# A change to a kernel

A Trainium2 kernel in raw Bass. Each change is traced through the code before it is run; then its result is given, and at the end why.

## The inputs

From the reference program:

~~~python
kernel_name = 'mk_gnn_resnorm_d2_gnn_r16_c14c93'
~~~

The reference program's inputs, by name, type and shape:

~~~text
x: float32 [6250, 16]
src: int32 [200000]
dst: int32 [200000]
edge_attr_16: float32 [200000, 16]
edge_attr_8: float32 [200000, 8]
node_vec1: float32 [6250, 1]
L0_gnn_W_msg_tp: float32 [16, 8, 16]
L0_gnn_W_msg_lin: float32 [16, 16]
L0_gnn_W_upd_tp: float32 [16, 16, 16]
L0_gnn_W_upd_lin: float32 [16, 16]
L1_gnn_W_msg: float32 [16, 256]
L1_gnn_b_msg: float32 [256]
L1_gnn_W_attn: float32 [16, 256]
L1_gnn_b_attn: float32 [256]
~~~

## The kernel

This version passes the check below. Parts that the changes do not touch are left out, as marked.

~~~python
from contextlib import ExitStack
import concourse.bass as bass
from concourse import mybir
F32 = mybir.dt.float32
F16 = mybir.dt.float16
BF16 = mybir.dt.bfloat16
I32 = mybir.dt.int32
ALU = mybir.AluOpType
ACT = mybir.ActivationFunctionType
AX = mybir.AxisListType.X
N = 6250
E = 200000
D = 16
DE = 8
# ... lines 15 to 21 stand in the diff
NG = NB * LO
NPAD = NB * 128 * LO
HIP = NB * 128
C = D * D
HEAD, TAIL = NPAD, NPAD + 128
ROWS = NPAD + 256
SKIP = ROWS
BIG = 1.0e38
SMP = 4
SBL = CH // SMP
TN = N // P
RN = 17
GP = 128
NT = 240
U = 8
MW = 12
KS = 99
EW = 51
HI3, MID2, LOW1, ONE1 = 0, 3 * D, 5 * D, 6 * D
assert GP * NT * J >= E + (J - 1) * N and NT % U == 0
# ... lines 42 to 45 left out
CUT = 512
# ... lines 47 to 51 left out
PAY_STEP = TOTAL_STEP + 6
FILL_STEP = PAY_STEP + 5
OVER_STEP = FILL_STEP + 2
KEY_STEP = OVER_STEP + 1 + 4 + 3 + 1 + 2 + 2
GROUP_STEPS = KEY_STEP + 5
def gnn(nc, x, src, dst, ea16, ea8, node_vec1, Wmt, Wml, Wut, Wul, Wm, bm, Wa, ba, out):
    ctx = ExitStack()
    with ctx:
        def sb(name, shape, dt=F32):
            return ctx.enter_context(nc.sbuf_tensor(name, shape, dt))
        def sem(name):
            return ctx.enter_context(nc.semaphore(name))
# ... lines 64 to 70 stand in the diff
        ident = sb("ident", [128, 128])
        ones = sb("ones", [128, 128])
        iota_i = sb("iota_i", [128, HI + 16], I32)
        iota_hi = sb("iota_hi", [128, HI], F16)
        iota_lo = sb("iota_lo", [128, LO])
        iota_p = sb("iota_p", [128, 3])
        xa = sb("xa", [128, NB, LO, D])
        y = sb("y", [128, NB, LO, D])
        yc = sb("yc", [128, NB, LO, D])
        stat = sb("stat", [128, 3, NG])
        w0 = sb("w0", [128, DE * D])
        wu = sb("wu", [128, C])
        wlin = sb("wlin", [128, 128])
        wul = sb("wul", [128, 128])
        w1 = sb("w1", [D + 1, D, 2, D])
        w1p = sb("w1p", [D + 1, 3, 2 * C], BF16)
        w1r = sb("w1r", [D + 1, 2 * C])
        w99 = sb("w99", [KS, 2 * C], BF16)
        identb = sb("identb", [128, 128], BF16)
        ends = sb("ends", [GP, 8])
# ... lines 91 to 96 stand in the diff
        xt_copied = sem("xt_copied")
        b_made = sem("b_made")
        b_copied = sem("b_copied")
        btab_out = [sem(f"btab_out{h}") for h in range(2)]
        table_cleared = sem("table_cleared")
        zero_made = sem("zero_made")
        x1_out = sem("x1_out")
        out_out = sem("out_out")
        with ExitStack() as st:
# ... lines 106 to 114 stand in the diff
            srow = tsb("srow", [P, P * SMP])
            junk = tsb("junk", [P, 2, P * SMP])
            fone = tsb("fone", [P, P * SMP])
            node = tsb("node", [P, TN + 1])
            iota_n = tsb("iota_n", [128, TN + 1 + NT], I32)
            cnt = tsb("cnt", [P, 2, TN + 1])
            blkf = tsb("blkf", [P, TN + 1])
            blki = tsb("blki", [P, TN + 1], I32)
            near = tsb("near", [P, 2, RN, SBL], I32)
            first = tsb("first", [P, TN + 1])
            ngi = tsb("ngi", [P, TN], I32)
            ngf = tsb("ngf", [P, 4, TN])
            pay = tsb("pay", [P, TN, 4])
            gidx = tsb("gidx", [P, TN], I32)
# ... lines 129 to 140 left out
            pg = st.enter_context(nc.psum_tensor("pg", [128, 2, CUT], F32))
            g_step = sem("group_step")
            near_in = [sem(f"near_in{c}") for c in range(SEARCHES)]
            gtab_set = sem("gtab_set")
            gtab_out = sem("gtab_out")
            gtab_in = sem("gtab_in")
            g_pe = sem("group_pe")
            w_step = sem("w_step")
            w99_in = sem("w99_in")
            bst = tsb("bst", [128, 2, LO, DE * D])
            pt = st.enter_context(nc.psum_tensor("pt", [128, 2, CUT], F32))
            pb = st.enter_context(nc.psum_tensor("pb", [128, 2, 2, CUT], F32))
            blk0 = m0[:, :, :].rearrange("p b (a j) -> p a b j", a=4)
            bj = lambda t: t[:, :].rearrange("p (b j) -> p b j", j=J)
# ... lines 155 to 162 stand in the diff
                nfull = FULL * 128 * LO
                sp.dma_start(xa[:, 0:FULL, :, :].rearrange("p b l c -> p b (l c)"),
                             x[0:nfull, :].rearrange("(b p l) c -> p b (l c)", p=128, l=LO)).then_inc(inputs_in, 16)
                sp.dma_start(xa[0:REST, FULL, :, :].rearrange("p l c -> p (l c)"),
                             x[nfull:nfull + REST * LO, :].rearrange("(p l) c -> p (l c)", l=LO)).then_inc(inputs_in, 16)
                sp.dma_start(xa[REST:REST + 1, FULL, 0:LAST, :].rearrange("p l c -> p (l c)"),
                             x[N - LAST:N, :].rearrange("(p l) c -> p (l c)", l=LAST)).then_inc(inputs_in, 16)
                sp.dma_start(w0[0:D, :], Wmt.rearrange("i j h -> i (j h)")).then_inc(inputs_in, 16)
                sp.dma_start(wu[0:D, :], Wut.rearrange("i h k -> i (h k)")).then_inc(inputs_in, 16)
                for l in range(LO):
                    s = slice(l * D, (l + 1) * D)
                    sp.dma_start(wlin[s, s], Wml).then_inc(inputs_in, 16)
                    sp.dma_start(wul[s, s], Wul).then_inc(inputs_in, 16)
# ... lines 176 to 182 stand in the diff
                    sp.dma_start(btab[b * 128 * LO:(b + 1) * 128 * LO, :].rearrange("(p l) c -> p (l c)", l=LO),
                                 bst[:, b % 2, :, :].rearrange("p l c -> p (l c)")).then_inc(btab_out[b % 2], 16)
                for h in range(2):
                    sp.wait_ge(btab_out[h], 16 * ((NB + 1 - h) // 2))
                sp.wait_ge(gtab_out, 16 * TN)
                sp.dma_start(gt[:, :, :].rearrange("p t c -> p (t c)"),
                             gtab.rearrange("(p t) c -> p (t c)", p=GP)).then_inc(gtab_in, 16)
                sp.wait_ge(w_step, 5)
                for n, part in enumerate((0, 1, 2, 0, 1, 0)):
                    sp.dma_start(w99[n * D:(n + 1) * D, :], w1p[0:D, part, :]).then_inc(w99_in, 16)
                for n in range(3):
                    sp.dma_start(w99[6 * D + n:6 * D + n + 1, :], w1p[D:D + 1, n, :]).then_inc(w99_in, 16)
# ... lines 195 to 200 left out
            def _(g):
                g.iota(iota_i[:, 0:HI], [[1, HI]], base=0, channel_multiplier=0).then_inc(consts_made, 1)
                g.iota(iota_i[:, HI:HI + 1], [[1, 1]], base=HEAD, channel_multiplier=1).then_inc(consts_made, 1)
# ... lines 204 to 223 left out
                for c in range(SEARCHES):
                    g.wait_ge(g_step, KNOWN_STEP[c] if c < 2 else BLOCK_STEP + (c - 1) * RN)
                    for i in range(RN):
                        n = c * RN + i
                        g.indirect_dma_start(near[:, c % 2, i, :], None, dst.rearrange("(b e) -> b e", e=SBL),
                                             bass.IndirectOffsetOnAxis(ap=blki[:, n:n + 1], axis=0)).then_inc(near_in[c], 16)
                g.wait_ge(g_step, PAY_STEP)
                g.wait_ge(gtab_set, 16)
                for n in range(TN):
                    g.indirect_dma_start(gtab, bass.IndirectOffsetOnAxis(ap=gidx[:, n:n + 1], axis=0), pay[:, n, :], None,
                                         bounds_check=GP * NT - 1, oob_is_err=False).then_inc(gtab_out, 16)
            @block.vector
            def _(v):
                v.wait_ge(consts_made, 7)
# ... lines 238 to 247 stand in the diff
                    ins.then_inc(g_step, 1)
                    v.wait_ge(g_step, count[0])
                def note(ins):
# ... lines 251 to 257 stand in the diff
                link(v.tensor_tensor(smpd[:, :, :], ident[0:P, 0:P].unsqueeze(2).to_broadcast([P, P, SMP]),
                                     smp[:, :].unsqueeze(1).to_broadcast([P, P, SMP]), ALU.mult))
                assert count[0] == SAMPLE_STEP
                v.wait_ge(g_pe, 1)
                link(v.tensor_copy(srow[:, :], pg[0:P, 0, 0:P * SMP]))
                for c in range(SEARCHES):
                    for n in range(c * RN, (c + 1) * RN):
                        if n >= 2:
                            v.wait_ge(g_step, count[0] - 1)
                        note(v.scalar_tensor_tensor(out=junk[:, n % 2, :], in0=srow[:, :], scalar=node[:, n:n + 1],
                                                    in1=fone[:, :], op0=ALU.is_lt, op1=ALU.mult,
                                                    accum_out=cnt[:, 0, n:n + 1]))
# ... lines 270 to 273 left out
                    assert count[0] == KNOWN_STEP[c]
                assert count[0] == BLOCK_STEP
                for n in range(TN + 1):
# ... lines 277 to 279 left out
                    note(v.scalar_tensor_tensor(out=junk[:, n % 2, 0:SBL], in0=near[:, n // RN % 2, n % RN, :], scalar=node[:, n:n + 1],
                                                in1=fone[:, 0:SBL], op0=ALU.is_lt, op1=ALU.mult,
                                                accum_out=cnt[:, 1, n:n + 1]))
                v.wait_ge(g_step, count[0])
                link(v.scalar_tensor_tensor(out=first[:, :], in0=blkf[:, :], scalar=float(SBL), in1=cnt[:, 1, :],
                                            op0=ALU.mult, op1=ALU.add))
                deg, num, run, has = (ngf[:, i, :] for i in range(4))
                link(v.tensor_tensor(deg, first[:, 1:], first[:, 0:TN], ALU.subtract))
# ... lines 288 to 293 left out
                assert count[0] == TOTAL_STEP
# ... lines 295 to 298 left out
                v.tensor_copy(pay[:, :, 0], first[:, 0:TN])
                v.tensor_copy(pay[:, :, 1], node[:, 0:TN])
                v.tensor_copy(pay[:, :, 2], first[:, 1:])
# ... lines 302 to 304 left out
                link(v.tensor_tensor(deg, deg, has, ALU.mult))
                link(v.tensor_scalar(gidx[:, :], deg, skip, None, ALU.add))
                assert count[0] == PAY_STEP
# ... lines 308 to 323 left out
                assert count[0] == FILL_STEP
# ... lines 325 to 328 left out
                assert count[0] == OVER_STEP
# ... lines 330 to 336 left out
                mask = lambda lo, n: m1[:, :, lo:lo + n].bitcast(F32)
                link(v.tensor_tensor(aa, grp[:, :], gfirst, ALU.subtract))
                link(v.scalar_tensor_tensor(out=aa, in0=aa, scalar=float(J), in1=begin, op0=ALU.mult, op1=ALU.add))
                link(v.tensor_scalar(lowest, aa, float(E - J), None, ALU.min))
# ... lines 341 to 343 left out
                slot = iota_lo[:, 0:J].unsqueeze(1).to_broadcast([GP, NT, J])
                v.tensor_tensor(va[:, :, :], slot, d1.unsqueeze(2).to_broadcast([GP, NT, J]), ALU.is_ge)
                link(v.tensor_tensor(vb[:, :, :], slot, d2.unsqueeze(2).to_broadcast([GP, NT, J]), ALU.is_lt))
                link(v.tensor_tensor(va[:, :, :], va[:, :, :], vb[:, :, :], ALU.mult))
                v.tensor_scalar(mask(3, J), va[:, :, :], 3 * BIG, -3 * BIG, ALU.mult, ALU.add)
                v.memset(tb[:, 0:1], 1.0)
                link(v.tensor_tensor(tb[:, 1:NT], nd[:, 1:NT], nd[:, 0:NT - 1], ALU.not_equal))
                v.tensor_scalar(mask(2, 1)[:, :, 0], tb[:, :], -BIG, None, ALU.mult)
# ... lines 352 to 354 left out
                v.tensor_scalar(ends[:, 3:4], nd[:, 0:1], -1.0, iota_p[:, 0:1], ALU.mult, ALU.add)
                v.tensor_scalar(iota_p[:, 1:2], iota_p[:, 0:1], 128.0, None, ALU.add)
                link(v.tensor_scalar(d1, nd, nd[:, 0:1], None, ALU.is_equal))
                assert count[0] == KEY_STEP
                link(v.scalar_tensor_tensor(out=d1, in0=d1, scalar=ends[:, 3:4], in1=nd, op0=ALU.mult, op1=ALU.add))
                link(v.tensor_scalar(d1, d1, -float(SKIP), None, ALU.add))
                v.tensor_tensor(d2[:, 0:NT - 1], d1[:, 0:NT - 1], tb[:, 1:NT], ALU.mult)
# ... lines 362 to 366 left out
                assert count[0] == GROUP_STEPS, count[0]
            @block.tensor
            def _(pe):
                pe.wait_ge(consts_made, 8)
                pe.wait_ge(g_step, SAMPLE_STEP)
                pe.matmul(pg[:, 0, 0:P * SMP], ones[0:P, :], smpd[:, :, :].rearrange("q p a -> q (p a)"),
# ... lines 373 to 386 left out
                    for r in range(4):
                        ins = pe.matmul(pb[:, (s // 2) % 2, s % 2, r * 128:(r + 1) * 128], xt[:, 4 * s + r, :], w0[:, :],
                                        start=True, stop=True)
                    ins.then_inc(b_made, 1)
                pe.wait_ge(g_step, TOTAL_STEP)
                pe.matmul(pg[:, 1, 0:1], tri[0:P, :], ngf[:, 2, TN - 1:TN], start=True, stop=True).then_inc(g_pe, 1)
                pe.wait_ge(g_step, FILL_STEP)
                pe.transpose(pg[0:4, 0, 0:128], prep[:, :], ident[:, :]).then_inc(g_pe, 1)
                pe.wait_ge(g_step, OVER_STEP)
                pe.transpose(pg[:, 1, 0:4], pre[:, 1, :], ident[0:4, 0:4]).then_inc(g_pe, 1)
                pe.wait_ge(g_step, KEY_STEP)
# ... lines 398 to 404 stand in the diff
                    act.wait_ge(xt_made, s + 1)
                    act.copy(xt[0:D, 4 * s:4 * s + 4, :].rearrange("c g n -> c (g n)"), pt[0:D, s % 2, :]).then_inc(xt_copied, 1)
                for s in range(NG // 4):
                    act.wait_ge(b_made, s + 1)
                    if s >= 4:
                        act.wait_ge(btab_out[(s // 2) % 2], 16 * (s // 4))
                    act.copy(bst[:, (s // 2) % 2, (s % 2) * 4:(s % 2) * 4 + 4, :].rearrange("p l c -> p (l c)"),
                             pb[:, (s // 2) % 2, s % 2, :]).then_inc(b_copied, 1)
        aggt = sb("aggt", [128, HIP])
# ... lines 414 to 439 stand in the diff
            features_in = [sem(f"l0_features_in{h}") for h in range(2)]
            src_kept = sem("l0_src_kept")
            ones_made = sem("l0_ones_made")
            high_split = sem("l0_high_split")
            rest_split = sem("l0_rest_split")
            mid_split = sem("l0_mid_split")
            low_split = sem("l0_low_split")
            join_out = [sem(f"l0_join_out{h}") for h in range(2)]
            z_done = sem("l0_z_done")
            msg_done = sem("l0_msg_done")
            hilo_done = sem("l0_hilo_done")
# ... lines 451 to 454 left out
            ohl_done = sem("l0_ohl_done")
            ohx_done = sem("l0_ohx_done")
            rows_made = sem("rows_made")
            stt_done = sem("l0_stt_done")
            ohh_done = sem("l0_ohh_done")
            used = sem("l0_used")
            zeroed = sem("l0_zeroed")
            summed = sem("l0_summed")
            agg_copied = sem("agg_copied")
            block = st.enter_context(nc.Block())
            def split(h, lo, hi):
                return joined[:, h, :, 0:EW - 1].bitcast(BF16)[:, :, lo:hi]
            @block.sync
            def _(sp):
# ... lines 469 to 479 stand in the diff
                    load_features(k + 2, h)
# ... lines 481 to 488 stand in the diff
                    sp.wait_ge(hilo_done, k + 1)
                    sp.nop(nofuse=True)
                    sp.wait_ge(src_kept, k + 1)
                    sp.nop(nofuse=True)
                    load(k + 2, h)
                def next_pair(t):
                    for h in range(2):
                        loads_after(2 * t + h, h)
                        features_after(2 * t + h - 1, 1 - h)
                        store(2 * t + h - 1, 1 - h)
                for h in range(2):
# ... lines 500 to 504 left out
                per = NPAD // 128
                view = rtab[0:NPAD, :].rearrange("(p r) c -> p (r c)", p=128)
                loads_after(0, 0)
                loads_after(1, 1)
                features_after(0, 0)
                store(0, 0)
                with sp.Fori(1, per + 1) as t:
                    next_pair(t)
                    sp.dma_start(view[:, bass.ds(t * 3 * C - 3 * C, 3 * C)], zrow[:, :]).then_inc(table_cleared, 16)
                with sp.Fori(per + 1, NBLK // 2 - 1) as t:
                    next_pair(t)
                features_after(NBLK - 3, (NBLK - 3) % 2)
# ... lines 517 to 528 stand in the diff
                    for i in range(J):
                        g.indirect_dma_start(bg[:, h, i, :], None, btab,
                                             bass.IndirectOffsetOnAxis(ap=mt[:, h, 0, i:i + 1], axis=0)).then_inc(gathered[h], 16)
                g.memset(zrow[:, :], 0.0).then_inc(rows_made, 1)
                g.wait_ge(rows_made, 1)
                g.memset(zrow[:, C:3 * C].rearrange("p (i a o) -> p i a o", i=D, a=2)[:, :, 0, :], 1.0).then_inc(rows_made, 1)
                g.memset(hrow[:, 0:C], -BIG).then_inc(rows_made, 1)
                g.memset(hrow[:, C:3 * C], 0.0).then_inc(rows_made, 1)
                gather(0, 0, 0)
                gather(1, 1, 0)
                with g.Fori(1, NBLK // 2) as t:
                    for h in range(2):
                        gather(2 * t + h, h, t)
            @block.vector
            def _(v):
                v.memset(zb[:, :], 0.0).then_inc(zeroed, 1)
                for h in range(2):
                    v.memset(split(h, ONE1, 2 * (EW - 1)), 1.0).then_inc(ones_made, 1)
                v.sem_inc(used, 2)
                def rest_of(k, h):
                    v.wait_ge(high_split, k + 1)
                    v.tensor_tensor(rest[:, h, :, :], e16[:, h, :, :], split(h, HI3, HI3 + D), ALU.subtract).then_inc(rest_split, 1)
                def lowest_of(k, h):
                    v.wait_ge(mid_split, k + 1)
                    v.tensor_tensor(split(h, LOW1, LOW1 + D), rest[:, h, :, :], split(h, MID2, MID2 + D), ALU.subtract).then_inc(low_split, 1)
# ... lines 554 to 574 stand in the diff
                            v.tensor_copy(s2[:, h, :, :], res[:, h, :, :]).then_inc(s2_done, 1)
                        if i == 2:
                            v.wait_ge(s2_done, k + 1)
                            v.tensor_tensor(s3[:, h, :, :], res[:, h, :, :], s2[:, h, :, :], ALU.subtract).then_inc(s3_done, 1)
                            lowest_of(k, h)
                        if i == 1:
                            v.wait_ge(ohx_done, k + 1)
                        if i in (3, 4, 5):
                            part = (s1, s2, s3)[i - 3]
# ... lines 584 to 590 stand in the diff
                    messages(2 * t + 1, 1, t)
                    stationaries(2 * t, 0)
                    messages(2 * t + 2, 0, t + 1)
                    stationaries(2 * t + 1, 1)
                messages(0, 0, 0)
                with v.Fori(0, NBLK // 2 - 1) as t:
                    pair(t)
                messages(NBLK - 1, 1, NBLK // 2 - 1)
                stationaries(NBLK - 2, 0)
                stationaries(NBLK - 1, 1)
                v.memset(aggt[:, HI:HIP], 0.0)
                v.wait_ge(summed, 1)
                v.tensor_copy(aggt[:, 0:CUT], pagg[:, 0, :]).then_inc(agg_copied, 1)
                v.tensor_copy(aggt[:, CUT:HI], pagg[:, 1, 0:HI - CUT]).then_inc(agg_copied, 1)
# ... lines 605 to 629 stand in the diff
                pe.matmul(pagg[:, 0, :], zb[:, 0:128], zb[:, :], start=True, stop=False, skip_group_check=True)
                pe.matmul(pagg[:, 1, 0:HI - CUT], zb[:, 0:128], zb[:, 0:HI - CUT], start=True, stop=False, skip_group_check=True)
                with pe.Fori(0, NBLK // 2) as t:
                    for h in range(2):
                        k = 2 * t + h
                        pe.wait_ge(stt_done, 3 * k + 3)
                        pe.wait_ge(ohh_done, J * k + J)
                        for i in range(J):
                            for a in range(3):
                                w = stt[:, h, a, i, :, :].rearrange("p l c -> p (l c)")
                                pe.matmul(pagg[:, 0, :], w, ohh[:, h, i, 0:CUT], start=False, stop=False, skip_group_check=True)
                                ins = pe.matmul(pagg[:, 1, 0:HI - CUT], w, ohh[:, h, i, CUT:HI], start=False, stop=False,
                                                skip_group_check=True)
                        ins.then_inc(used, 1)
                pe.matmul(pagg[:, 0, :], zb[:, 0:128], zb[:, :], start=False, stop=True, skip_group_check=True)
                pe.matmul(pagg[:, 1, 0:HI - CUT], zb[:, 0:128], zb[:, 0:HI - CUT], start=False, stop=True,
                          skip_group_check=True).then_inc(summed, 1)
        def layer_norm(v, step, base):
# ... lines 648 to 650 left out
            v.tensor_scalar(stat[:, 1, :], stat[:, 0, :], 1.0 / D, None, ALU.mult).then_inc(step, 1)
            v.wait_ge(step, base + 2)
            v.tensor_tensor(a(yc), a(y), stat[:, 1, :].unsqueeze(2).to_broadcast([128, NG, D]), ALU.subtract).then_inc(step, 1)
            v.wait_ge(step, base + 3)
            v.tensor_tensor(a(y), a(yc), a(yc), ALU.mult).then_inc(step, 1)
# ... lines 656 to 658 left out
            v.tensor_scalar(stat[:, 1, :], stat[:, 0, :], 1.0 / D, EPS, ALU.mult, ALU.add).then_inc(step, 1)
            return base + 6
        def layer_norm_end(v, step, base, root):
# ... lines 662 to 665 left out
            v.tensor_tensor(a(y), a(yc), stat[:, 0, :].unsqueeze(2).to_broadcast([128, NG, D]), ALU.mult).then_inc(step, 1)
            return base + 2
        with ExitStack() as st:
            def tsb(name, shape, dt=F32):
                return st.enter_context(nc.sbuf_tensor(name, shape, dt))
# ... lines 671 to 675 left out
            pa = st.enter_context(nc.psum_tensor("pa", [128, 2, CUT], F32))
            pc = st.enter_context(nc.psum_tensor("pc", [128, 2, CUT], F32))
            pu = st.enter_context(nc.psum_tensor("pu", [128, 2, CUT], F32))
            pv = st.enter_context(nc.psum_tensor("pv", [128, 2, CUT], F32))
# ... lines 680 to 713 left out
            def _(v):
# ... lines 715 to 718 left out
                v.tensor_scalar(flat(agg), psum_flat(pa), D ** -0.5, None, ALU.mult).then_inc(agg_in, 1)
# ... lines 720 to 722 left out
                for s in range(NG // 2):
# ... lines 724 to 726 left out
                    v.tensor_tensor(prod[:, s % 2, :, :, :], pc[:, s % 2, :].rearrange("p (r h k) -> p r h k", r=2, h=D),
                                    ag[:, 2 * s:2 * s + 2, :].unsqueeze(3).to_broadcast([128, 2, D, D]),
                                    ALU.mult).then_inc(prod_done, 1)
# ... lines 730 to 732 left out
                v.tensor_scalar(flat(yc), flat(xa), 2.0, None, ALU.mult).then_inc(n_step, 1)
# ... lines 734 to 737 left out
                v.scalar_tensor_tensor(out=flat(y), in0=psum_flat(pv), scalar=D ** -0.5, in1=flat(yc), op0=ALU.mult,
# ... lines 739 to 754 left out
        with ExitStack() as st:
            def tsb(name, shape, dt=F32):
                return st.enter_context(nc.sbuf_tensor(name, shape, dt))
            mt = tsb("mt1", [GP, U, MW], I32)
            edge = tsb("edge", [GP, U, J, EW], I32)
# ... lines 760 to 768 left out
            pw = st.enter_context(nc.psum_tensor("pw", [128, 4, CUT], F32))
            ps = st.enter_context(nc.psum_tensor("ps", [128, 2, CUT], F32))
# ... lines 771 to 792 left out
            def tile(t, q, off):
                m = q + off
                if isinstance(t, int) and not 0 <= U * t + m < NT:
# ... lines 796 to 799 left out
            def wait(eng, what, value):
                if not isinstance(value, int) or value > 0:
# ... lines 802 to 811 left out
            def _(sp):
                def load(n, q):
                    sp.dma_start(mt[:, q, :], meta1.rearrange("p t c -> p (t c)")[:, bass.ds(n * MW, MW)]).then_inc(meta_in[q], 16)
# ... lines 815 to 822 left out
            def _(g):
                g.memset(state[:, U - 1, :], 0.0).then_inc(primed, 1)
                g.wait_ge(primed, 1)
                def body(t, q):
                    if at := tile(t, q, -2):
                        n, b, r = at
                        g.wait_ge(st_done, n + 1)
                        g.nop(nofuse=True)
                        g.indirect_dma_start(rtab, bass.IndirectOffsetOnAxis(ap=mt[:, b, 1:2], axis=0),
                                             state[:, b, :], None,
                                             bounds_check=ROWS - 1, oob_is_err=False).then_inc(scattered[b], 16)
                    if at := tile(t, q, 2):
                        n, b, r = at
                        g.wait_ge(edge_in[b % 4], 16 * (2 * r + b // 4 + 1))
                        wait(g, w_used, 2 + H * (n - 3) if not isinstance(n, int) or n >= 4 else 0)
                        g.nop(nofuse=True)
                        for i in range(J):
                            g.indirect_dma_start(xg[:, b % 4, i, :], None, x1tab,
                                                 bass.IndirectOffsetOnAxis(ap=edge[:, b, i, EW - 1:EW], axis=0)).then_inc(x_in[b % 4], 16)
                    if at := tile(t, q, 5):
                        n, b, r = at
# ... lines 844 to 847 left out
                        g.indirect_dma_start(edge[:, b, :, :].rearrange("p j c -> p (j c)"), None, etab,
                                             bass.IndirectOffsetOnAxis(ap=mt[:, b, 0:1], axis=0)).then_inc(edge_in[b % 4], 16)
# ... lines 850 to 853 left out
            def _(act):
                act.wait_ge(primed, 1)
                def body(t, q):
                    now, ahead = tile(t, q, 0), tile(t, q, 1)
                    if now:
# ... lines 859 to 861 left out
                        for half in range(2):
                            act.wait_ge(less, 2 * n + half + 1)
                            s = work[:, b % 4, half * H:(half + 1) * H, :, 0, :]
                            act.activation(s, s, ACT.Exp).then_inc(exped, 1)
                    if at := tile(t, q, 2):
                        n, b, r = at
                        act.wait_ge(turned, n + 1)
                        wait(act, w_made, J * (n - 1))
                        act.copy(et[:, b % 2, :, :], pt[0:KS, b % 2, :, :]).then_inc(et_copied, 1)
                    if ahead:
                        n, b, r = ahead
                        for i in range(J):
# ... lines 874 to 876 left out
                            act.activation(s, s, ACT.Identity, bias=mt[:, b, 3 + i:4 + i].bitcast(F32)).then_inc(masked, 1)
                    if at := tile(t, q, -1):
                        n, b, r = at
                        act.wait_ge(summed, n + 1)
                        act.copy(state[:, b, C:3 * C], ps[:, b % 2, :]).then_inc(st_done, 1)
                rounds(act, body, 2, 1)
            @block.tensor
            def _(pe):
                pe.wait_ge(primed, 1)
                def body(t, q):
                    def weigh(at, i):
                        n, b, r = at
# ... lines 889 to 892 left out
                    def total(at, i):
                        n, b, r = at
# ... lines 895 to 904 left out
                    if next_but_one:
# ... lines 906 to 908 left out
                        for i in range(J):
                            ins = pe.transpose(pt[0:KS, b % 2, i, :], edge[:, b, i, 0:EW - 1].bitcast(BF16)[:, 0:KS], identb[:, :])
# ... lines 911 to 932 left out
            def _(v):
                v.sem_inc(w_used, 2)
                v.wait_ge(primed, 1)
                def word(b, i):
                    return mt[:, b, i:i + 1].bitcast(F32)
                def edges(at, i):
                    n, b, r = at
                    v.wait_ge(w_made, J * n + i + 2)
                    v.tensor_tensor(work[:, b % 4, i:i + 2, :, :, :].rearrange("p j i a o -> p (j i) (a o)"),
                                    pw[:, i % 4:i % 4 + 2, :].rearrange("p j (i c) -> p (j i) c", i=D),
                                    xg[:, b % 4, i:i + 2, :].rearrange("p j i -> p (j i)").unsqueeze(2).to_broadcast([GP, 2 * D, 2 * D]),
                                    ALU.mult).then_inc(w_used, 1)
                def maxima(at):
                    n, b, r = at
                    s = work[:, b % 4, :, :, 0, :]
                    out = lambda lo, hi: top[:, lo:hi, :].rearrange("p j (i o) -> p j i o", i=D)
# ... lines 949 to 963 left out
                    for half in range(2):
                        for i in range(half * H, (half + 1) * H, 2):
                            s = work[:, b % 4, i:i + 2, :, 0, :]
                            ins = v.tensor_tensor(s, s, channels(state[:, b, 0:C]).unsqueeze(1).to_broadcast([GP, 2, D, D]),
                                                  ALU.subtract)
                        ins.then_inc(less, 1)
                def products(at, half):
                    n, b, r = at
                    v.wait_ge(exped, 2 * n + half + 1)
                    for i in range(half * H, (half + 1) * H, 2):
                        w = work[:, b % 4, i:i + 2, :, :, :]
                        ins = v.tensor_tensor(w[:, :, :, 1, :], w[:, :, :, 1, :], w[:, :, :, 0, :], ALU.mult)
                    ins.then_inc(p_done, 1)
                def carry_on(at):
                    n, b, r = at
                    v.wait_ge(corr_done, n + 1)
                    wait(v, st_done, n)
                    v.tensor_tensor(channels(carry[:, b % 2, :], 2), channels(state[:, (b - 1) % U, C:3 * C], 2),
                                    channels(corr[:, b % 4, :]).unsqueeze(2).to_broadcast([GP, D, 2, D]),
                                    ALU.mult).then_inc(carried, 1)
                def body(t, q):
# ... lines 985 to 989 left out
                    if ahead:
                        v.wait_ge(x_in[ahead[1] % 4], 16 * J * (2 * ahead[2] + ahead[1] // 4 + 1))
                        for i in range(0, J, 2):
                            edges(ahead, i)
                    if now:
                        for half in range(2):
                            products(now, half)
                rounds(v, body, 1, 1)
        with ExitStack() as st:
            def tsb(name, shape, dt=F32):
                return st.enter_context(nc.sbuf_tensor(name, shape, dt))
# ... lines 1001 to 1010 left out
            rows = tsb("rows", [GP, 2], I32)
# ... lines 1012 to 1025 left out
            def part(s, a, f):
# ... lines 1027 to 1033 left out
            def _(pe):
# ... lines 1035 to 1037 left out
                for a in range(2):
                    for f in range(4):
                        for s in range(2):
                            pe.transpose(pm[:, n // 4, n % 4, :], part(s, a, f), ident[:, :])
# ... lines 1042 to 1054 left out
            def _(v):
                for s in range(2):
                    v.tensor_scalar(kd[:, s, :], ident[0:GP, 0:GP], ends[:, s:s + 1], None, ALU.mult).then_inc(step, 1)
# ... lines 1058 to 1061 left out
                v.tensor_tensor(rowf[:, 0:2], rowf[:, 0:2], rowf[:, 2:4], ALU.mult).then_inc(step, 1)
                v.wait_ge(step, 6)
                v.tensor_scalar(rows[:, :], rowf[:, 0:2], float(SKIP), None, ALU.add).then_inc(step, 1)
                v.wait_ge(ht_in, 32)
                for s in range(2):
                    v.tensor_copy(both[:, s, :].rearrange("p (i a o) -> p i a o", i=D, a=2),
                                  ht[:, s, 0:C].rearrange("p (i o) -> p i o", i=D).unsqueeze(2).to_broadcast([GP, D, 2, D])).then_inc(m_beside, 1)
# ... lines 1069 to 1081 left out
                v.tensor_scalar(neg[:, :], neg[:, :], -BIG, None, ALU.mult).then_inc(step, 1)
# ... lines 1083 to 1089 left out
                wide = neg[:, 1:].unsqueeze(1).to_broadcast([128, 4, 2 * GP - 1])
# ... lines 1091 to 1097 left out
                v.tensor_tensor(sums, sums, wgt[:, :, :], ALU.mult).then_inc(weighed, 1)
                v.wait_ge(weighed, 1)
                for f in range(4):
                    ins = v.tensor_tensor_scan(run[:, f, :], dec[:, f, :], seq(1, f), 0.0, ALU.mult, ALU.add)
# ... lines 1102 to 1112 left out
            def _(g):
                g.wait_ge(ht_made, 2)
                for s in range(2):
                    g.indirect_dma_start(rtab, bass.IndirectOffsetOnAxis(ap=rows[:, s:s + 1], axis=0),
# ... lines 1117 to 1119 left out
        with ExitStack() as st:
            def tsb(name, shape, dt=F32):
                return st.enter_context(nc.sbuf_tensor(name, shape, dt))
# ... lines 1123 to 1150 left out
            def _(g):
                for b in range(NB):
                    s = tab[:, b % 3, :, 0, :]
                    g.wait_ge(guessed, b + 1)
                    g.tensor_tensor(s, s, inv[:, b % 2, :, :], ALU.mult).then_inc(off_by, 1)
            @block.vector
            def _(v):
                for b in range(NB):
# ... lines 1159 to 1161 left out
                    v.tensor_tensor(t, t, inv[:, b % 2, :, :], ALU.mult).then_inc(f_step, 1)
                    v.wait_ge(off_by, b + 1)
                    v.wait_ge(f_step, 3 * b + 1)
                    v.scalar_tensor_tensor(out=t, in0=s, scalar=-2.0, in1=t, op0=ALU.add, op1=ALU.mult).then_inc(f_step, 1)
# ... lines 1166 to 1183 left out
_INS = ['x', 'src', 'dst', 'edge_attr_16', 'edge_attr_8', 'node_vec1', 'L0_gnn_W_msg_tp', 'L0_gnn_W_msg_lin',
        'L0_gnn_W_upd_tp', 'L0_gnn_W_upd_lin', 'L1_gnn_W_msg', 'L1_gnn_b_msg', 'L1_gnn_W_attn', 'L1_gnn_b_attn']
_OUTS = [((N, D), 'float32')]
def kernel(**inputs):
# ... lines 1188 to 1193 left out
    for name in _INS:
        a = _np.ascontiguousarray(inputs[name])
        arrays[f"in_{name}_dram"] = a
        args.append(nc.dram_tensor(f"in_{name}_dram", a.shape, _mybir.dt.from_np(a.dtype), kind="ExternalInput").ap())
    for i, (shape, dtype) in enumerate(_OUTS):
        dt = _mybir.dt.from_np(_np.dtype(dtype))
        args.append(nc.dram_tensor(f"out_{i}_dram", shape, dt, kind="ExternalOutput").ap())
# ... lines 1201 to 1203 left out
~~~

## The check

Each version is built for the chip and then run in the instruction-level simulator with its race detector on. The run must end, and the outputs must be finite and agree with the reference within bounds. A version can fail by a data race, a semaphore race, a deadlock, NaN or inf, wrong values, a read of memory that it has not written, or a refusal by the build. The simulator fills memory that was never written with NaN and refuses most reads of bytes that still belong to an earlier tile.

## Change 1, to the kernel above

~~~diff
--- before.py
+++ after.py
@@ -15,7 +15,15 @@
 P = 125
 CH = E // P
 J = 8
-NBLK = CH // J
+LANES, HALVES = 128, 2
+Q = LANES // HALVES
+QE = E // Q
+NBLK = 2 * (-(-QE // (2 * HALVES * J)))
+LE = NBLK * J
+SECOND = QE - LE
+TWICE = LE - SECOND
+OUTSIDE = 1 << 10
+assert NBLK % 2 == 0 and SECOND > 0 and J <= TWICE < 2 * J
 LO = 8
 HI = -(-N // LO)
 NB = -(-HI // 128)
@@ -64,7 +72,7 @@
         btab = nc.dram_tensor("btab", (NPAD, DE * D), F32, kind="Internal").ap()
         x1tab = nc.dram_tensor("x1tab", (NPAD, D), F32, kind="Internal").ap()
         rtab = nc.dram_tensor("rtab", (ROWS, 3 * C), F32, kind="Internal").ap()
-        meta0 = nc.dram_tensor("meta0", (P, NBLK, 4 * J), I32, kind="Internal").ap()
+        meta0 = nc.dram_tensor("meta0", (LANES, NBLK, 4 * J), I32, kind="Internal").ap()
         etab = nc.dram_tensor("etab", (E, EW), I32, kind="Internal").ap()
         meta1 = nc.dram_tensor("meta1", (GP, NT, MW), I32, kind="Internal").ap()
         gtab = nc.dram_tensor("gtab", (GP * NT, 4), F32, kind="Internal").ap()
@@ -91,6 +99,7 @@
         consts_made = sem("consts_made")
         inputs_in = sem("inputs_in")
         index_in = sem("index_in")
+        sample_in = sem("sample_in")
         meta_step = sem("meta_step")
         meta_out = sem("meta_out")
         xt_made = sem("xt_made")
@@ -106,9 +115,10 @@
             def tsb(name, shape, dt=F32):
                 return st.enter_context(nc.sbuf_tensor(name, shape, dt))
             xt = ctx.enter_context(nc.sbuf_tensor("xt", [128, NG, 128], F32))
-            srci = tsb("srci", [P, CH], I32)
-            dsti = tsb("dsti", [P, CH], I32)
-            m0 = tsb("m0", [P, NBLK, 4 * J], I32)
+            srci = tsb("srci", [LANES, LE], I32)
+            dsti = tsb("dsti", [LANES, LE], I32)
+            smpi = tsb("smpi", [P, SMP], I32)
+            m0 = tsb("m0", [LANES, NBLK, 4 * J], I32)
             m1 = tsb("m1", [GP, NT, MW], I32)
             smp = tsb("smp", [P, SMP])
             smpd = tsb("smpd", [P, P, SMP])
@@ -155,8 +165,11 @@
             block = st.enter_context(nc.Block())
             @block.sync
             def _(sp):
-                sp.dma_start(srci[:, :], src.rearrange("(p j) -> p j", p=P)).then_inc(index_in, 16)
-                sp.dma_start(dsti[:, :], dst.rearrange("(p j) -> p j", p=P)).then_inc(index_in, 16)
+                sp.dma_start(smpi[:, :], dst.rearrange("(p a e) -> p a e", p=P, a=SMP)[:, :, 0], allow_slow_non_contiguous=True).then_inc(sample_in, 16)
+                for to, edges in ((srci, src), (dsti, dst)):
+                    for half, at in enumerate((0, SECOND)):
+                        sp.dma_start(to[half * Q:(half + 1) * Q, :],
+                                     edges.rearrange("(q e) -> q e", q=Q)[:, at:at + LE]).then_inc(index_in, 16)
                 sp.wait_ge(consts_made, 15)
                 sp.dma_start(gtab.rearrange("(p t) c -> p (t c)", p=GP),
                              gt[:, :, :].rearrange("p t c -> p (t c)")).then_inc(gtab_set, 16)
@@ -176,7 +189,7 @@
                 for n, (w, b) in enumerate(((Wa, ba), (Wm, bm))):
                     sp.dma_start(w1[0:D, :, n, :], w.rearrange("k (i o) -> k i o", i=D)).then_inc(inputs_in, 16)
                     sp.dma_start(w1[D:D + 1, :, n, :], b.rearrange("(a i o) -> a i o", a=1, i=D)).then_inc(inputs_in, 16)
-                sp.wait_ge(meta_step, 7)
+                sp.wait_ge(meta_step, 9)
                 sp.dma_start(meta0, m0[:, :, :]).then_inc(meta_out, 16)
                 for b in range(NB):
                     sp.wait_ge(b_copied, 2 * (b + 1))
@@ -238,10 +251,14 @@
                 v.tensor_copy(iota_hi[:, :], iota_i[:, 0:HI]).then_inc(meta_step, 1)
                 v.tensor_copy(iota_lo[:, :], iota_i[:, 0:LO]).then_inc(meta_step, 1)
                 v.tensor_copy(iota_p[:, 0:1], iota_i[:, HI:HI + 1]).then_inc(meta_step, 1)
-                v.wait_ge(index_in, 32)
+                v.wait_ge(index_in, 64)
                 v.tensor_copy(blk0[:, 0], bj(dsti)).then_inc(meta_step, 1)
                 v.tensor_scalar(blk0[:, 1], bj(srci), 3, None, ALU.logical_shift_right).then_inc(meta_step, 1)
                 v.tensor_scalar(blk0[:, 2], bj(srci), LO - 1, None, ALU.bitwise_and).then_inc(meta_step, 1)
+                v.wait_ge(meta_step, 7)
+                for b, n in ((0, J), (1, TWICE - J)):
+                    again = blk0[Q:LANES, 1, b, 0:n]
+                    v.tensor_scalar(again, again, OUTSIDE, None, ALU.bitwise_or).then_inc(meta_step, 1)
                 count = [0]
                 def link(ins):
                     count[0] += 1
@@ -251,7 +268,8 @@
                     count[0] += 1
                     ins.then_inc(g_step, 1)
                 v.tensor_copy(identb[:, :], ident[:, :])
-                v.tensor_copy(smp[:, :], dsti[:, :].rearrange("p (a e) -> p a e", a=SMP)[:, :, 0])
+                v.wait_ge(sample_in, 16)
+                v.tensor_copy(smp[:, :], smpi[:, :])
                 v.memset(fone[:, :], 1.0)
                 v.tensor_copy(grp[:, :], iota_n[:, TN + 1:])
                 link(v.tensor_copy(node[:, :], iota_n[0:P, 0:TN + 1]))
@@ -398,7 +416,7 @@
                 pe.matmul(pg[:, 0, 0:1], shift[:, :], ends[:, 4:5], start=True, stop=True).then_inc(g_pe, 1)
             @block.scalar
             def _(act):
-                act.wait_ge(index_in, 32)
+                act.wait_ge(index_in, 64)
                 act.copy(blk0[:, 3], bj(srci)).then_inc(meta_step, 1)
                 act.wait_ge(consts_made, 15)
                 for s in range(NG // 4):
@@ -414,26 +432,26 @@
         with ExitStack() as st:
             def tsb(name, shape, dt=F32):
                 return st.enter_context(nc.sbuf_tensor(name, shape, dt))
-            mt = tsb("mt", [P, 2, 4, J], I32)
-            hilo = tsb("hilo", [P, 2, 2, J])
-            e8 = tsb("e8", [P, 2, J, DE])
-            e16 = tsb("e16", [P, 2, J, D])
-            joined = tsb("joined", [P, 2, J, EW], I32)
-            rest = tsb("rest", [P, 2, J, D])
-            bg = tsb("bg", [P, 2, J, DE * D])
-            msg = tsb("msg", [P, 2, J, D])
-            sact = tsb("sact", [P, 2, J, D])
-            s1 = tsb("s1", [P, 2, J, D], BF16)
-            s2 = tsb("s2", [P, 2, J, D], BF16)
-            s3 = tsb("s3", [P, 2, J, D], BF16)
-            res = tsb("res", [P, 2, J, D])
-            ohl = tsb("ohl", [P, 2, J, LO], BF16)
-            stt = tsb("stt", [P, 2, 3, J, LO, D], BF16)
-            ohh = tsb("ohh", [P, 2, J, HI], BF16)
-            zb = tsb("zb", [P, CUT], BF16)
+            mt = tsb("mt", [LANES, 2, 4, J], I32)
+            hilo = tsb("hilo", [LANES, 2, 2, J])
+            e8 = tsb("e8", [LANES, 2, J, DE])
+            e16 = tsb("e16", [LANES, 2, J, D])
+            joined = tsb("joined", [LANES, 2, J, EW], I32)
+            rest = tsb("rest", [LANES, 2, J, D])
+            bg = tsb("bg", [LANES, 2, J, DE * D])
+            msg = tsb("msg", [LANES, 2, J, D])
+            sact = tsb("sact", [LANES, 2, J, D])
+            s1 = tsb("s1", [LANES, 2, J, D], BF16)
+            s2 = tsb("s2", [LANES, 2, J, D], BF16)
+            s3 = tsb("s3", [LANES, 2, J, D], BF16)
+            res = tsb("res", [LANES, 2, J, D])
+            ohl = tsb("ohl", [LANES, 2, J, LO], BF16)
+            stt = tsb("stt", [LANES, 2, 3, J, LO, D], BF16)
+            ohh = tsb("ohh", [LANES, 2, J, HI], BF16)
+            zb = tsb("zb", [LANES, CUT], BF16)
             zrow = tsb("zrow", [128, 3 * C])
             hrow = tsb("hrow", [128, 3 * C])
-            ohx = tsb("ohx", [P, 2, J, LO, D], BF16)
+            ohx = tsb("ohx", [LANES, 2, J, LO, D], BF16)
             pagg = st.enter_context(nc.psum_tensor("pagg", [128, 2, CUT], F32))
             loaded = [sem(f"l0_loaded{h}") for h in range(2)]
             gathered = [sem(f"l0_gathered{h}") for h in range(2)]
@@ -469,11 +487,13 @@
                 def load(k, h):
                     sp.dma_start(mt[:, h, :, :].rearrange("p a j -> p (a j)"),
                                  meta0.rearrange("p b c -> p (b c)")[:, bass.ds(k * 4 * J, 4 * J)]).then_inc(loaded[h], 16)
-                    sp.dma_start(e8[:, h, :, :].rearrange("p j c -> p (j c)"),
-                                 ea8.rearrange("(p j) c -> p (j c)", p=P)[:, bass.ds(k * J * DE, J * DE)]).then_inc(loaded[h], 16)
+                    for half, at in enumerate((0, SECOND)):
+                        sp.dma_start(e8[half * Q:(half + 1) * Q, h, :, :].rearrange("p j c -> p (j c)"),
+                                     ea8.rearrange("(q e) c -> q (e c)", q=Q)[:, bass.ds(k * J * DE + at * DE, J * DE)]).then_inc(loaded[h], 16)
                 def load_features(k, h):
-                    sp.dma_start(e16[:, h, :, :].rearrange("p j c -> p (j c)"),
-                                 ea16.rearrange("(p j) c -> p (j c)", p=P)[:, bass.ds(k * J * D, J * D)]).then_inc(features_in[h], 16)
+                    for half, at in enumerate((0, SECOND)):
+                        sp.dma_start(e16[half * Q:(half + 1) * Q, h, :, :].rearrange("p j c -> p (j c)"),
+                                     ea16.rearrange("(q e) c -> q (e c)", q=Q)[:, bass.ds(k * J * D + at * D, J * D)]).then_inc(features_in[h], 16)
                 def features_after(k, h):
                     sp.wait_ge(rest_split, k + 1)
                     sp.nop(nofuse=True)
@@ -481,8 +501,15 @@
                 def store(k, h):
                     sp.wait_ge(low_split, k + 1)
                     sp.nop(nofuse=True)
-                    sp.dma_start(etab.rearrange("(p j) c -> p (j c)", p=P)[:, bass.ds(k * J * EW, J * EW)],
-                                 joined[:, h, :, :].rearrange("p j c -> p (j c)")).then_inc(join_out[h], 16)
+                    rows = etab.rearrange("(q e) c -> q (e c)", q=Q)
+                    late = max(TWICE - k * J, 0) if isinstance(k, int) else 0
+                    if late < J:
+                        parts = ((0, Q, 0, 0), (Q, LANES, late, SECOND))
+                    else:
+                        parts = ((0, Q // 2, 0, 0), (Q // 2, Q, 0, 0))
+                    for lo, hi, first, at in parts:
+                        sp.dma_start(rows[lo % Q:lo % Q + hi - lo, bass.ds((k * J + first + at) * EW, (J - first) * EW)],
+                                     joined[lo:hi, h, first:J, :].rearrange("p j c -> p (j c)")).then_inc(join_out[h], 16)
                 def loads_after(k, h):
                     sp.wait_ge(z_done, k + 1)
                     sp.nop(nofuse=True)
@@ -517,12 +544,12 @@
                 for k in range(NBLK - 3, NBLK):
                     store(k, k % 2)
                 for h in range(2):
-                    sp.wait_ge(join_out[h], 16 * (NBLK // 2 + 1))
+                    sp.wait_ge(join_out[h], 32 * (NBLK // 2 + 1))
                 sp.wait_ge(table_cleared, 16 * (per + 2))
             @block.gpsimd
             def _(g):
                 def gather(k, h, t):
-                    g.wait_ge(loaded[h], 32 * (t + 1))
+                    g.wait_ge(loaded[h], 48 * (t + 1))
                     if not isinstance(t, int):
                         g.wait_ge(msg_done, k - 1)
                     g.nop(nofuse=True)
@@ -554,21 +581,21 @@
                 def messages(k, h, t):
                     v.wait_ge(gathered[h], 16 * J * (t + 1))
                     z = bg[:, h, :, :].rearrange("p s (j h) -> p s j h", j=DE)
-                    v.tensor_tensor(z, z, e8[:, h, :, :].unsqueeze(3).to_broadcast([P, J, DE, D]), ALU.mult).then_inc(z_done, 1)
+                    v.tensor_tensor(z, z, e8[:, h, :, :].unsqueeze(3).to_broadcast([LANES, J, DE, D]), ALU.mult).then_inc(z_done, 1)
                     v.wait_ge(z_done, k + 1)
                     v.tensor_copy(hilo[:, h, :, :], mt[:, h, 1:3, :]).then_inc(hilo_done, 1)
                     v.tensor_reduce(msg[:, h, :, :], bg[:, h, :, :].rearrange("p s (j h) -> p s h j", j=DE), AX,
                                     ALU.add).then_inc(msg_done, 1)
                     v.wait_ge(hilo_done, k + 1)
-                    v.tensor_tensor(ohl[:, h, :, :], iota_lo[0:P, :].unsqueeze(1).to_broadcast([P, J, LO]),
-                                    hilo[:, h, 1, :].unsqueeze(2).to_broadcast([P, J, LO]), ALU.is_equal).then_inc(ohl_done, 1)
+                    v.tensor_tensor(ohl[:, h, :, :], iota_lo[0:LANES, :].unsqueeze(1).to_broadcast([LANES, J, LO]),
+                                    hilo[:, h, 1, :].unsqueeze(2).to_broadcast([LANES, J, LO]), ALU.is_equal).then_inc(ohl_done, 1)
                 def stationaries(k, h):
                     v.wait_ge(used, k + 1)
                     v.wait_ge(act_done, 2 * k + 2)
                     v.tensor_tensor(res[:, h, :, :], sact[:, h, :, :], s1[:, h, :, :], ALU.subtract).then_inc(res_done, 1)
                     rest_of(k, h)
                     for i in range(J):
-                        v.tensor_scalar(ohh[:, h, i, :], iota_hi[0:P, :], hilo[:, h, 0, i:i + 1], None,
+                        v.tensor_scalar(ohh[:, h, i, :], iota_hi[0:LANES, :], hilo[:, h, 0, i:i + 1], None,
                                         ALU.is_equal).then_inc(ohh_done, 1)
                         if i == 0:
                             v.wait_ge(res_done, k + 1)
@@ -584,7 +611,7 @@
                             if i == 5:
                                 v.wait_ge(s3_done, k + 1)
                             v.tensor_tensor(stt[:, h, i - 3, :, :, :],
-                                            part[:, h, :, :].unsqueeze(2).to_broadcast([P, J, LO, D]),
+                                            part[:, h, :, :].unsqueeze(2).to_broadcast([LANES, J, LO, D]),
                                             ohx[:, h, :, :, :],
                                             ALU.mult).then_inc(stt_done, 1)
                 def pair(t):
@@ -605,25 +632,25 @@
             @block.scalar
             def _(act):
                 for h in range(2):
-                    act.sem_inc(join_out[h], 16)
+                    act.sem_inc(join_out[h], 32)
                 act.wait_ge(ones_made, 2)
                 with act.Fori(0, NBLK // 2) as t:
                     for h in range(2):
                         k = 2 * t + h
-                        act.wait_ge(features_in[h], 16 * (t + 1))
-                        act.wait_ge(join_out[h], 16 * (t + 1))
+                        act.wait_ge(features_in[h], 32 * (t + 1))
+                        act.wait_ge(join_out[h], 32 * (t + 1))
                         act.copy(split(h, HI3, MID2).rearrange("p j (a c) -> p j a c", a=3),
-                                 e16[:, h, :, :].unsqueeze(2).to_broadcast([P, J, 3, D])).then_inc(high_split, 1)
-                        act.wait_ge(loaded[h], 32 * (t + 1))
+                                 e16[:, h, :, :].unsqueeze(2).to_broadcast([LANES, J, 3, D])).then_inc(high_split, 1)
+                        act.wait_ge(loaded[h], 48 * (t + 1))
                         act.copy(joined[:, h, :, EW - 1], mt[:, h, 3, :]).then_inc(src_kept, 1)
                         act.wait_ge(ohl_done, k + 1)
-                        act.copy(ohx[:, h, :, :, :], ohl[:, h, :, :].unsqueeze(3).to_broadcast([P, J, LO, D])).then_inc(ohx_done, 1)
+                        act.copy(ohx[:, h, :, :, :], ohl[:, h, :, :].unsqueeze(3).to_broadcast([LANES, J, LO, D])).then_inc(ohx_done, 1)
                         act.wait_ge(msg_done, k + 1)
                         act.activation(sact[:, h, :, :], msg[:, h, :, :], ACT.Silu, scale=float((D * DE) ** -0.5)).then_inc(act_done, 1)
                         act.activation(s1[:, h, :, :], msg[:, h, :, :], ACT.Silu, scale=float((D * DE) ** -0.5)).then_inc(act_done, 1)
                         act.wait_ge(rest_split, k + 1)
                         act.copy(split(h, MID2, LOW1).rearrange("p j (a c) -> p j a c", a=2),
-                                 rest[:, h, :, :].unsqueeze(2).to_broadcast([P, J, 2, D])).then_inc(mid_split, 1)
+                                 rest[:, h, :, :].unsqueeze(2).to_broadcast([LANES, J, 2, D])).then_inc(mid_split, 1)
             @block.tensor
             def _(pe):
                 pe.wait_ge(zeroed, 1)
~~~

### Trace

1. Hunks in order.
- Constants: `LANES`, `Q`, `QE`, `NBLK`, `LE`, `SECOND`, `TWICE`, `OUTSIDE`.
- `meta0` gets 128 lanes; semaphore `sample_in` is new.
- `srci`, `dsti`, `m0` are reshaped; `smpi` is new.
- Sync loads: one sample DMA, four index DMAs.
- `meta_step` wait 7 becomes 9.
- Vector: `index_in` 64, a wait for 7, two `bitwise_or` on `blk0[Q:LANES, 1, b, 0:n]`; `smp` from `smpi`.
- Scalar: `index_in` 64.
- Layer 0 tiles go from P to 128 partitions.
- `load`, `load_features` and `store` are split in halves; final `join_out` wait 32 per round; `loaded` 48; broadcast shapes; scalar waits 32/32/48, `sem_inc` 32.

2. Constants. QE = 200000/64 = 3125. NBLK = 2·ceil(3125/32) = 196. LE = 1568, SECOND = 1557, TWICE = 11. The assert holds: 196 is even, 1557 > 0, 8 <= 11 < 16. Lanes 0..63 hold edges 0..1567 of each segment q, lanes 64..127 hold 1557..3124. Edges 1557..1567 are present twice.

3. Space. `srci` and `dsti` fall from 6400 to 6272 bytes per partition each, `m0` from 25600 to 25088; `smpi` adds 16 bytes. The layer 0 tiles keep their bytes per partition. Space closes.

4. Index and sample loads. `edges.rearrange("(q e) -> q e", q=Q)[:, at:at + LE]` takes 0..1567 or 1557..3124 into 64 partitions from 0 or 64. Four increments of 16 make 64, which both readers await. The sample DMA reads dst[1600p + 400a], which is what `dsti` viewed as `p (a e)` gave with 1600 edges per partition. Its last dimension is strided, which the Trainium skill's DMA page describes as one descriptor per element: 500 descriptors, slow but far below 65,535 per engine. `allow_slow_non_contiguous=True` is a builder argument about which no printed line says more. `smpi` is read only after `v.wait_ge(sample_in, 16)`.

5. `meta_step`. Three iota copies make 3, three vector `blk0` writes make 6, the Scalar copy makes 7. Can Vector wait for ever at 7? Scalar's copy needs only `index_in` 64, and SP issues those DMAs before any wait. No cycle. All seven increments are needed to reach 7, and the last two come from Vector after its own wait, so neither wait can be met by a different set. SP's 9 covers both ORs before `meta0` is written out.

6. The ORs. Plane 1 holds src >> 3. `blk0[Q:LANES, 1, 0, 0:8]` and `blk0[Q:LANES, 1, 1, 0:3]` mark 8 + 3 = 11 duplicates. They start at partition 64, have one source, and use the same class of integer op as `bitwise_and`. The wait for 7 orders them after the shift that wrote the bytes. hi is at most 781, so the result is 1024..1805, while `iota_hi` runs 0..781: `ohh` is all zero for those edges and `pagg` receives nothing from them. Plane 0 (the gather index) and plane 3 (the kept src) are untouched, so the gather stays in bounds and `joined` stays true.

7. `load`. Three DMAs of 16: one for `mt`, two for `e8`. For round t the total is 48(t+1); GpSimd and Scalar wait for exactly that. Could load k+2 add to the count before both have passed? `loads_after` waits `z_done` (Vector after the gathers, so after GpSimd's wait) and `src_kept` (after Scalar's wait). It could not. Bounds at k=195: the half at SECOND starts at edge 1557 + 1560 = 3117 and ends at 3124, the last of the segment.

8. `load_features`. Two DMAs make 32 per round, awaited as 32(t+1). The next load follows `rest_split`, itself after `high_split`. The last in-loop trip t=96 loads 193 and 194; `features_after(193, 1)` loads 195. Closed.

9. `store`, first trips. `store(0, 0)` has an int k: late = 11 >= 8, so parts are lanes 0..31 and 32..63, rows `0:32` and `32:64`; two DMAs, 32 counts. Lanes 64..127 write nothing. In the loop, t=1, h=0 calls `store(1, 1)`, but k is an expression there, so late is 0 rather than 3. The upper lanes therefore write edges 1565..1572 whole.

10. Does that collide? Lower lanes at k=194 write 1552..1559, and at k=195 write 1560..1567. Edges 1565..1567 are thus written by store 1 and by store 195, with the same features and the same unmodified src. Are they ordered? Same-queue DMAs are not ordered by the queue, as the Trainium skill's DMA page states, so a semaphore chain is needed. Store 1 raises `join_out[1]` from 32 to 64 after both its DMAs land. Scalar at t=1, h=1 does `act.wait_ge(join_out[h], 32 * (t + 1))`, i.e. 64, before `high_split` of k=3. Every later `high_split` follows it on Scalar, `rest_split` waits `high_split`, Scalar's `mid_split` waits `rest_split`, and `lowest_of` waits `mid_split`. Store 195 waits `low_split` 196. The writes are ordered and the bytes equal.

11. Coverage of `etab`. Lower lanes write 0..1567, upper lanes from k=1 write 1565..3124: no row is left unwritten. The loop at t=96 makes stores 191 and 192; the tail makes 193, 194, 195 with int k and late 0. The two parts of one k touch disjoint rows.

12. `join_out` totals. Scalar's initial 32 plus 98 stores × 32 = 3168 = 32·99, the final wait. Each store of a slot is gated by Scalar's wait for the previous one, so counts do not mix. Reuse of `joined` waits for both DMAs.

13. Other 128-lane reads. `meta0`, `e8`, `e16` fill all 128 partitions; `iota_lo` and `iota_hi` have 128. Matmuls now contract over 128 rows of `stt`, `ohh` and `zb`, all written in full; output stays 128 × 512 or 270 columns, one bank each. The zero-clearing trip with per = 56 fits in the 96 loop trips.

14. Weighing. The riskiest access is the doubled write of edges 1565..1567, closed by `act.wait_ge(join_out[h], 32 * (t + 1))`. The doubled messages are closed by the OR with 1024. What remains is builder handling of the strided sample DMA and of the extra dynamic offsets, which nothing printed contradicts. The forecast is a pass.

Verdict before the run: it passes the check (chance of passing: 89 in 100).

### Result

The version passed the check. It also gave the right result on a Trainium2 chip.

## Why change 1 passed

A near version failed with a semaphore race:

~~~text
SemaphoreRace: DVE (I-463) waits for semaphore $104 meta_step >= 5, which can be met by DVE (I-455) (incremented it to 1), DVE (I-456) (incremented it to 2), DVE (I-457) (incremented it to 3), DVE (I-459) (incremented it to 4), DVE (I-460) (incremented it to 5) and also by DVE (I-455) (incremented it to 1), DVE (I-456) (incremented it to 2), DVE (I-457) (incremented it to 3), DVE (I-459) (incremented it to 4), Activation (I-968) (incremented it to 7): on hardware the wait may pass after either.
~~~

From that version to this one:

~~~diff
--- before.py
+++ after.py
@@ -256,5 +256,5 @@
                 v.tensor_scalar(blk0[:, 1], bj(srci), 3, None, ALU.logical_shift_right).then_inc(meta_step, 1)
                 v.tensor_scalar(blk0[:, 2], bj(srci), LO - 1, None, ALU.bitwise_and).then_inc(meta_step, 1)
-                v.wait_ge(meta_step, 5)
+                v.wait_ge(meta_step, 7)
                 for b, n in ((0, J), (1, TWICE - J)):
                     again = blk0[Q:LANES, 1, b, 0:n]
~~~

The place most easily broken is the order between the shift that writes `blk0[:, 1]` and the new `bitwise_or`, which rewrites part of it in place. `meta_step` has two sources. DVE adds three for the iota copies and three for the `blk0` writes, and Scalar adds one for `blk0[:, 3]`, whenever that copy ends.

The near version waited for 5. The message gives two sets that meet it: I-455, I-456, I-457, I-459 and I-460, or the first four with Activation's I-968. By order, I-460 is likely the shift. In the second set the wait passes without I-460, so the OR could read or be overwritten by unfinished bytes. That outcome was not run on a chip. The Trainium skill's VectorE page says the DRAIN does not make a same-engine read-after-write safe, so the wait matters.

`v.wait_ge(meta_step, 7)` needs every increment issued before the ORs, 3 + 3 + 1, and the ORs' own two come later. Only one set meets it, and SP's wait for 9 likewise needs all. The rule, that a wait must not be satisfiable by different increments, comes from the message. The kernel before the change had no DVE wait there; SP's wait for 7, the full count, protected it.

The trace in hindsight. The forecast was right. Step 5 decided it: it counted 3 + 3 + 1, noted that the ORs come after the wait, and found that no other set reaches 7 or 9. Step 6 named what that orders. The recount agrees: 11 duplicates, 9 increments, 98 stores per slot, 32·99 = 3168. Step 14 ranked the doubled `etab` write as riskiest; it is closed by step 10's chain, while the near run broke at step 5's place. Step 4 left `allow_slow_non_contiguous=True` and step 14 the dynamic offsets to unseen builder handling; the passing build and run settle both, and the chip's right result supports them.

To carry over. When an engine must wait on its own earlier write through a semaphore that another engine also increments, count every increment that can arrive by then, unless it is ordered after the increments counted, and wait for the full sum, not for the position of the write in its own stream.
